# A change to a kernel

A Trainium2 kernel in Tile for eight cores. Each change is traced through the code before it is run; then its result is given, and at the end why.

## The inputs

From the reference program:

~~~python
kernel_name = 'mk_adaln_ffn_d1_seqx_r8_603a12'
~~~

The reference program's inputs, by name, type and shape, before any split over the cores:

~~~text
x: bfloat16 [128, 32, 512]
cond_128: bfloat16 [128, 128]
L0_cond_W0: bfloat16 [128, 128]
L0_cond_b0: bfloat16 [128]
L0_cond_W1: bfloat16 [128, 128]
L0_cond_b1: bfloat16 [128]
L0_cond_W2: bfloat16 [128, 8]
L0_cond_b2: bfloat16 [8]
L0_cond_weight: bfloat16 [8, 32, 32, 1]
L0_cond_bias_k: bfloat16 [8, 32]
L0_ffn_w_gate: bfloat16 [1376, 512]
L0_ffn_w_up: bfloat16 [1376, 512]
L0_ffn_w_down: bfloat16 [512, 1376]
~~~

## The kernel

This version passes the check below.

~~~python
import contextlib
import concourse.bass as bass
import concourse.tile as tile
from concourse import dve_ops, mybir
F32 = mybir.dt.float32
BF16 = mybir.dt.bfloat16
F16 = mybir.dt.float16
U16 = mybir.dt.uint16
I32 = mybir.dt.int32
ALU = mybir.AluOpType
ACTF = mybir.ActivationFunctionType
AX = mybir.AxisListType
GROUPS = [list(range(8))]
THIRDS = ((0, 16), (16, 16), (32, 11))
def input_shard_spec():
    eight = ("core_a", "core_b", "hbm")
    return {
        "x": (eight, None, None),
        "cond_128": (eight, None),
        "L0_ffn_w_down": (eight, None),
    }
class Plan:
    HOP = 180
    SAME = {"DVE": 125, "ACT": 60, "POOL": 60}
    def __init__(self):
        self.ops, self.last_w, self.readers = [], {}, {}
    def op(self, eng, dur, fn, r=(), w=(), pr=0.0, lat=0):
        deps = set()
        for k in r:
            if k in self.last_w:
                deps.add(self.last_w[k])
        for k in w:
            if k in self.last_w:
                deps.add(self.last_w[k])
            deps.update(self.readers.get(k, ()))
        i = len(self.ops)
        self.ops.append((eng, dur, fn, deps, pr, lat))
        for k in w:
            self.last_w[k] = i
            self.readers[k] = []
        for k in r:
            self.readers.setdefault(k, []).append(i)
    def place(self):
        lanes, when = {}, {}
        def put(i):
            if i in when:
                return
            eng, dur, fn, deps, pr, lat = self.ops[i]
            ready = 0
            for d in deps:
                put(d)
                e2, d2, l2 = self.ops[d][0], self.ops[d][1], self.ops[d][5]
                ready = max(ready, when[d] + d2 + l2 + (self.SAME.get(eng, 0) if e2 == eng else self.HOP))
            lane = lanes.setdefault(eng, [])
            t = ready
            for a, b in lane:
                if t + dur <= a:
                    break
                t = max(t, b)
            lane.append((t, t + dur))
            lane.sort()
            when[i] = t
        for i in sorted(range(len(self.ops)), key=lambda i: (self.ops[i][4], i)):
            put(i)
        return when
    def emit(self):
        when = self.place()
        for i in sorted(when, key=lambda i: (when[i], i)):
            self.ops[i][2]()
def kernel(tc, ins, outs):
    nc = tc.nc
    x, cond = ins["x"], ins["cond_128"]
    W0, b0, W1, b1 = (ins["L0_cond_" + n] for n in ("W0", "b0", "W1", "b1"))
    W2, b2, weight, bias_k = (ins["L0_cond_" + n] for n in ("W2", "b2", "weight", "bias_k"))
    wg, wu, wd = (ins["L0_ffn_w_" + n] for n in ("gate", "up", "down"))
    out = outs[0]
    pid = nc.sync.partition_id()
    plan = Plan()
    def PE(n, fn, r, w, pr):
        plan.op("PE", n, fn, r, w, pr)
    def V(cols, fn, r, w, pr):
        plan.op("DVE", 65 + 1.04 * cols, fn, r, w, pr)
    def A(cols, fn, r, w, pr, bias=0):
        plan.op("ACT", 55 + 0.83 * cols + bias * 95, fn, r, w, pr)
    def G(cols, fn, r, w, pr):
        plan.op("POOL", max(163, 100 + 1.97 * cols), fn, r, w, pr)
    with contextlib.ExitStack() as es:
        P = es.enter_context(tc.sbuf_pool(name="persist", bufs=1))
        PS = es.enter_context(tc.psum_pool(name="psum", bufs=1))
        pg = [PS.tile([128, 512], F32, name=f"pg{i}") for i in range(4)]
        ptr = [PS.tile([128, 1024], BF16, name=f"ptr{i}") for i in range(2)]
        pd = [PS.tile([128, 512], F32, name=f"pd{i}") for i in range(2)]
        class Ring:
            def __init__(self, name, shape, dtype, n):
                self.t = [P.tile(shape, dtype, name=f"{name}{i}") for i in range(n)]
                self.i, self.name = 0, name
            def get(self):
                k = self.i % len(self.t)
                self.i += 1
                return self.t[k], f"{self.name}{k}"
        nring = 4
        R_am = Ring("am", [128, 48], F32, nring)
        R_sc = Ring("sc", [128, 48], BF16, nring)
        R_inv = Ring("inv", [128, 48], BF16, nring)
        R_q = Ring("q", [128, 512], F16, nring)
        R_xs = Ring("xs", [128, 512], F32, 2)
        R_dq = Ring("dq", [128, 512], BF16, nring)
        R_sg = Ring("sg", [128, 512], F32, 3)
        R_h = Ring("h", [128, 512], F32, 3)
        R_su = Ring("su", [128, 352], F32, 2)
        R_y = Ring("y", [128, 512], F32, 2)
        R_ob = Ring("ob", [128, 512], BF16, 4)
        nptr = [0]
        def get_ptr():
            k = nptr[0] % 2
            nptr[0] += 1
            return ptr[k], f"ptr{k}"
        gu_mine = [P.tile([128, 4, 2, 4, n], BF16, name=f"gu_mine{i}") for i, (_, n) in enumerate(THIRDS)]
        GU = [P.tile([128, 8, 4, 2, 4, n], BF16, name=f"GU{i}") for i, (_, n) in enumerate(THIRDS)]
        wd_mine = P.tile([128, 11, 64], BF16, name="wd_mine")
        WD = P.tile([128, 8, 11, 64], BF16, name="WD")
        every = [P.tile([128, 8, 512], BF16, name=f"every{s}") for s in range(3)]
        every += [P.tile([128, 8, 256], BF16, name=f"every3{c}") for c in range(2)]
        cc = es.enter_context(
            tc.collective(
                replica_groups=GROUPS,
                shared_outs=[t[:].rearrange("p r k u j g -> p r (k u j g)") for t in GU]
                + [WD[:].rearrange("p r c o -> p r (c o)")]
                + [t[:] for t in every],
                sems=9,
            )
        )
        def gather(i, dst, src, r, w, pr, us):
            def fn():
                inc = cc.remote_dma_broadcast_einops(dst, src, remote_sem=cc.sems[i], repeat="R p f -> S p R f")
                cc.wait_inc(cc.sems[i], inc, acquire=[dst])
            plan.op("POOL", 60, fn, r, w, pr, lat=us * 1000 + 1700)
        def load(eng, dst, src, w, pr, us=1.8, dur=0):
            q = {"SP": nc.sync, "ACT": nc.scalar, "POOL": nc.gpsimd}[eng]
            plan.op(eng, dur or {"SP": 390, "ACT": 390, "POOL": 540}[eng], lambda: q.dma_start(out=dst, in_=src), (), w, pr, lat=us * 1000)
        ident = P.tile([128, 128], BF16, name="ident")
        cnd = P.tile([16, 128], BF16, name="cnd")
        W0t = P.tile([128, 128], BF16, name="W0t")
        wt = P.tile([128, 3, 512], BF16, name="wt")
        b0t = P.tile([128, 1], BF16, name="b0t")
        b1t = P.tile([128, 1], BF16, name="b1t")
        W1b = P.tile([128, 128], BF16, name="W1b")
        W1t = P.tile([128, 128], F32, name="W1t")
        W2t = P.tile([128, 8], F32, name="W2t")
        b2t = P.tile([16, 8], F32, name="b2t")
        xt = P.tile([128, 4, 512], BF16, name="xt")
        wdt = P.tile([64, 1376], BF16, name="wdt")
        sel = P.tile([16, 16, 32], F32, name="sel")
        mask = P.tile([128, 4], BF16, name="mask")
        w4r = P.tile([128, 2, 4, 32], BF16, name="w4r")
        bkr = P.tile([8, 4, 32], BF16, name="bkr")
        plan.op("POOL", 950, lambda: None, (), (), -20)
        plan.op("ACT", 1300, lambda: nc.scalar.preload_act_table(ACTF.Gelu), (), ("table",), -9)
        G(128, lambda: nc.gpsimd.memset(ident[:], 1.0), (), ("ident",), -8)
        G(
            90,
            lambda: nc.gpsimd.affine_select(
                out=ident[:], in_=ident[:], compare_op=ALU.is_equal, fill=0.0, base=0, pattern=[[-1, 128]], channel_multiplier=1
            ),
            ("ident",),
            ("ident",),
            -8,
        )
        wv = [w[:, :].rearrange("(i r) h -> r i h", r=8) for w in (wg, wu)]
        def load_rows(ti, pr):
            n = 64 if ti < 2 else 44
            for u in range(2):
                load(
                    "SP",
                    wt[n * u : n * u + n, ti, :],
                    wv[u][bass.ds(pid, 1), 64 * ti : 64 * ti + n, :].rearrange("r i h -> (r i) h"),
                    (f"wt{ti}{u}",),
                    pr,
                    dur=550,
                )
        xv = x[:, :, :].rearrange("(s b) c h -> (b c) s h", s=4)
        plan.op("SP", 950, lambda: None, (), (), -11)
        load("ACT", cnd[:], cond[:, :], ("cnd",), -10)
        load("ACT", W0t[:], W0[:, :], ("W0t",), -10)
        load("ACT", b0t[:], b0[:].unsqueeze(1), ("b0t",), -10)
        load("ACT", W1b[:], W1[:, :], ("W1b",), -10)
        load_rows(0, -9.9)
        load("POOL", W2t[:], W2[:, :], ("W2t",), -7.8)
        load("POOL", b1t[:], b1[:].unsqueeze(1), ("b1t",), -7.8)
        load("POOL", b2t[:], b2[:].unsqueeze(0).broadcast_to([16, 8]), ("b2t",), -7.7)
        for i in range(2):
            load(
                "SP",
                w4r[:, i],
                weight[4 * i : 4 * i + 4, :, :, :].rearrange("k o i u -> (k o) (i u)").unsqueeze(1).broadcast_to([128, 4, 32]),
                (f"w4r{i}",),
                -9.85,
            )
        load("POOL", bkr[:], bias_k[:, :].unsqueeze(1).broadcast_to([8, 4, 32]), ("bkr",), -7.6)
        load_rows(1, -9.8)
        load("SP", xt[:, 0], xv[:, 0], ("xt0",), -9.7)
        load_rows(2, -9.4)
        load("SP", xt[:, 1:4], xv[:, 1:4], ("xt1", "xt2", "xt3"), -9.3, us=3)
        load("SP", wdt[:], wd[:, :], ("wdt",), -9.2)
        V(
            512,
            lambda: nc.vector.tensor_copy(sel[:], ident[:16, :16].unsqueeze(2).broadcast_to([16, 16, 32])),
            ("ident",),
            ("sel",),
            -7.5,
        )
        G(4, lambda: nc.gpsimd.memset(mask[:], 0.0), (), ("mask",), -7.5)
        for b in range(4):
            G(1, lambda b=b: nc.gpsimd.memset(mask[32 * b : 32 * b + 32, b : b + 1], 1.0), (), ("mask",), -7.5)
        G(64, lambda: nc.gpsimd.memset(wd_mine[:, 10, :], 0.0), (), ("wd_mine",), 5)
        QMAX = 0.9375
        def scales(v, p, Gn, cols, rk, pr, fast=False):
            am, kam = R_am.get()
            sc, ksc = R_sc.get()
            inv, kinv = R_inv.get()
            hi = am[:p, :Gn].bitcast(U16).rearrange("p (n two) -> p n two", two=2)[:, :, 1]
            V(
                cols,
                lambda: nc.vector.tensor_reduce(am[:p, :Gn], v, AX.X, ALU.max, apply_absolute_value=True),
                rk,
                (kam,),
                pr,
            )
            V(
                Gn,
                lambda: nc.vector.tensor_scalar(am[:p, :Gn], am[:p, :Gn], 1e-30, 4.0, ALU.max, ALU.mult),
                (kam,),
                (kam,),
                pr,
            )
            V(
                Gn,
                lambda: nc.vector.tensor_scalar(
                    inv[:p, :Gn].bitcast(U16), hi, 0x7F80, 0x7F80, ALU.bitwise_xor, ALU.bitwise_and
                ),
                (kam,),
                (kinv,),
                pr,
            )
            T, eng = (V, nc.vector) if fast else (G, nc.gpsimd)
            T(
                Gn,
                lambda: eng.tensor_scalar(
                    sc[:p, :Gn].bitcast(U16), inv[:p, :Gn].bitcast(U16), -1.0, 254.0 * 128, ALU.mult, ALU.add
                ),
                (kinv,),
                (ksc,),
                pr + 0.001,
            )
            return (sc[:p, :Gn], ksc), (inv[:p, :Gn], kinv)
        def scaled(dst, src, inv):
            nc.vector.custom_op(dve_ops.TENSOR_MUL_SAT, out=dst, in0=src, in1=inv, s0=QMAX, s1=-QMAX)
        MAGIC = 1.5 * 2.0**30
        def quantise(v, q_in, q_out, dq_out, bcast, p, Gn, cols, rk, dqk, pr, dq_in=None, dq_bcast=None):
            (sc, ksc), (inv, kinv) = scales(v, p, Gn, cols, rk, pr)
            qt, kq, qflat = q_out
            V(cols, lambda: scaled(qt, q_in, bcast(inv)), tuple(rk) + (kinv,), (kq,), pr)
            V(
                cols / 4,
                lambda: nc.vector.tensor_scalar(
                    qflat.bitcast(U16), qflat.bitcast(U16), MAGIC, MAGIC, ALU.add, ALU.subtract
                ),
                (kq,),
                (kq,),
                pr,
            )
            qd = qt if dq_in is None else dq_in
            bcd = bcast if dq_bcast is None else dq_bcast
            G(cols, lambda: nc.gpsimd.tensor_tensor(dq_out, qd, bcd(sc), ALU.mult), (kq, ksc), (dqk,), pr)
        MAGIC32 = 1.5 * 2.0**43
        def quantise_y(src, ky, dq, kdq, pr, fast):
            (sc, ksc), (inv, kinv) = scales(src[:].rearrange("p (g j) -> p g j", j=32), 128, 16, 512, (ky,), pr, fast)
            xs, kxs = R_xs.get()
            t, kt = R_q.get()
            V(
                260,
                lambda: nc.vector.tensor_scalar(xs[:].bitcast(I32), src[:].bitcast(I32), MAGIC32, MAGIC32, ALU.add, ALU.subtract),
                (ky,),
                (kxs,),
                pr,
            )
            V(
                512,
                lambda: scaled(jg(t[:], 16), xs[:].rearrange("p (g j) -> p j g", j=32), spread16(inv)),
                (kxs, kinv),
                (kt,),
                pr,
            )
            V(
                128,
                lambda: nc.vector.tensor_scalar(t[:].bitcast(U16), t[:].bitcast(U16), MAGIC, MAGIC, ALU.add, ALU.subtract),
                (kt,),
                (kt,),
                pr,
            )
            T, eng = (V, nc.vector) if fast else (G, nc.gpsimd)
            T(
                256 if fast else 512,
                lambda: eng.tensor_tensor(jg(dq[:], 16), jg(t[:], 16), spread16(sc), ALU.mult),
                (kt, ksc),
                (kdq,),
                pr,
            )
        cT = P.tile([128, 16], BF16, name="cT")
        h1 = P.tile([128, 16], F32, name="h1")
        h2 = P.tile([128, 16], F32, name="h2")
        nlg = P.tile([16, 8], F32, name="nlg")
        nmx = P.tile([16, 1], F32, name="nmx")
        ex = P.tile([16, 9], F32, name="ex")
        rs = P.tile([128, 4], F32, name="rs")
        wk = P.tile([128, 33, 8], BF16, name="wk")
        AF = P.tile([128, 4, 33], F32, name="AF")
        An = P.tile([128, 4, 33], F32, name="An")
        Ahc = P.tile([128, 4, 32], BF16, name="Ahc")
        Alc = P.tile([128, 4, 32], BF16, name="Alc")
        Ah = P.tile([128, 4, 4, 32], BF16, name="Ah")
        Al = P.tile([128, 4, 4, 32], BF16, name="Al")
        prod = P.tile([128, 4, 33, 8], F32, name="prod")
        PE(70, lambda: nc.tensor.transpose(ptr[0][:, 0:16], cnd[:], ident[:16, :16]), ("cnd", "ident"), ("ptr0",), 0)
        V(16, lambda: nc.vector.tensor_copy(cT[:], ptr[0][:, 0:16]), ("ptr0",), ("cT",), 0)
        V(70, lambda: nc.vector.tensor_copy(W1t[:], W1b[:]), ("W1b", "cT"), ("W1t",), 0.1)
        PE(70, lambda: nc.tensor.matmul(pd[0][:, 0:16], W0t[:], cT[:], start=True, stop=True), ("W0t", "cT"), ("pd0",), 0)
        A(16, lambda: nc.scalar.activation(h1[:], pd[0][:, 0:16], ACTF.Gelu, bias=b0t[:]), ("pd0", "b0t", "table"), ("h1",), 0)
        PE(430, lambda: nc.tensor.matmul(pd[1][:, 0:16], W1t[:], h1[:], start=True, stop=True), ("W1t", "h1"), ("pd1",), 0)
        A(16, lambda: nc.scalar.activation(h2[:], pd[1][:, 0:16], ACTF.Gelu, bias=b1t[:]), ("pd1", "b1t", "table"), ("h2",), 0)
        plan.op("ACT", 1300, lambda: nc.scalar.preload_act_table(ACTF.Exp), ("h2",), ("table",), 0)
        PE(430, lambda: nc.tensor.matmul(pd[0][:16, 0:8], h2[:], W2t[:], start=True, stop=True), ("W2t", "h2"), ("pd0",), 0)
        V(
            8,
            lambda: nc.vector.tensor_tensor_reduce(
                nlg[:], pd[0][:16, 0:8], b2t[:], scale=-1.0, scalar=3.0e38, op0=ALU.add, op1=ALU.min, accum_out=nmx[:]
            ),
            ("pd0", "b2t"),
            ("nlg", "nmx"),
            0,
        )
        A(
            8,
            lambda: nc.scalar.activation(ex[:, 0:8], nlg[:], ACTF.Exp, bias=nmx[:], scale=-1.0, accum_out=ex[:, 8:9]),
            ("nlg", "nmx", "table"),
            ("ex",),
            0,
        )
        psw = ptr[1][:].rearrange("p (k o) -> p k o", o=32)
        for t in range(2):
            PE(
                130,
                lambda t=t: nc.tensor.transpose(
                    psw[:, 4 * t : 4 * t + 4, :].rearrange("p k o -> p (k o)"),
                    w4r[:, t, :, :].rearrange("p r i -> p (r i)"),
                    ident[:],
                ),
                ("w4r0", "w4r1", "ident"),
                ("ptr1",),
                -1,
            )
        PE(
            100,
            lambda: nc.tensor.transpose(ptr[1][:, 512:520], bkr[:].rearrange("k r o -> k (r o)"), ident[:8, :8]),
            ("bkr", "ident"),
            ("ptr1",),
            -1,
        )
        A(256, lambda: nc.scalar.copy(wk[:, 0:32, :], psw[:, 0:8, :].rearrange("p k o -> p o k")), ("ptr1",), ("wka",), 0)
        A(8, lambda: nc.scalar.copy(wk[:, 32, :], ptr[1][:, 512:520]), ("ptr1",), ("wkb",), 0)
        plan.op("ACT", 1300, lambda: nc.scalar.preload_act_table(ACTF.Silu), ("ex", "wka", "wkb"), ("table",), 0)
        def build_A(s0, n, bank, pr):
            ps = pd[bank][:, 0 : 9 * n].rearrange("p (s k) -> p s k", k=9)
            pk = f"pd{bank}"
            sl = slice(s0, s0 + n)
            for s in range(n):
                PE(
                    430,
                    lambda s=s: nc.tensor.matmul(
                        ps[:, s],
                        sel[:, 4 * (s0 + s) : 4 * (s0 + s) + 4, :].rearrange("q b i -> q (b i)"),
                        ex[:],
                        start=True,
                        stop=True,
                    ),
                    ("sel", "ex"),
                    (pk,),
                    pr,
                )
            if n == 1:
                ar, kar = ps, pk
                T, eng = V, nc.vector
            else:
                art = P.tile([128, n, 9], F32, name="ar")
                V(9 * n, lambda: nc.vector.tensor_copy(art[:], ps), (pk,), ("ar",), pr)
                ar, kar = art[:], "ar"
                T, eng = G, nc.gpsimd
            k = f"{s0}"
            for s in range(n):
                T(
                    264,
                    lambda s=s: eng.tensor_tensor(
                        prod[:, s0 + s], wk[:], ar[:, s, 0:8].unsqueeze(1).broadcast_to([128, 33, 8]), ALU.mult
                    ),
                    ("wka", "wkb", kar),
                    (f"prod{k}",),
                    pr,
                )
            V(n, lambda: nc.vector.reciprocal(rs[:, sl], ar[:, :, 8]), (kar,), (f"rs{k}",), pr)
            V(264 * n, lambda: nc.vector.tensor_reduce(AF[:, sl], prod[:, sl], AX.X, ALU.add), (f"prod{k}",), (f"AF{k}",), pr)
            bro = rs[:, sl].unsqueeze(2)
            T(
                33 * n,
                lambda: eng.tensor_tensor(Ahc[:, sl], AF[:, sl, 0:32], bro.broadcast_to([128, n, 32]), ALU.mult),
                (f"AF{k}", f"rs{k}"),
                (f"Ahc{k}",),
                pr,
            )
            T(
                33 * n,
                lambda: eng.tensor_tensor(An[:, sl], AF[:, sl], bro.broadcast_to([128, n, 33]), ALU.mult),
                (f"AF{k}", f"rs{k}"),
                (f"An{k}",),
                pr,
            )
            def spread(dst, src):
                nc.vector.tensor_tensor(
                    dst[:, sl],
                    src[:, sl].unsqueeze(2).broadcast_to([128, n, 4, 32]),
                    mask[:].unsqueeze(1).unsqueeze(3).broadcast_to([128, n, 4, 32]),
                    ALU.mult,
                )
            V(64 * n + 64, lambda: spread(Ah, Ahc), (f"Ahc{k}", "mask"), [f"Ah{s}" for s in range(s0, s0 + n)], pr)
            T(
                32 * n,
                lambda: eng.tensor_tensor(Alc[:, sl], An[:, sl, 0:32], Ahc[:, sl], ALU.subtract),
                (f"An{k}", f"Ahc{k}"),
                (f"Alc{k}",),
                pr,
            )
            V(64 * n + 64, lambda: spread(Al, Alc), (f"Alc{k}", "mask"), [f"Al{s}" for s in range(s0, s0 + n)], pr)
        yqT = [P.tile([128, 4, 128], BF16, name=f"yqT{s}") for s in range(4)]
        def spread16(a):
            return a.unsqueeze(1).broadcast_to([a.shape[0], 32, a.shape[1]])
        def jg(t, n):
            return t.rearrange("p (j g) -> p j g", g=n)
        def make_y(s, pr):
            yp = pd[0]
            PE(
                430 if s == 0 else 270,
                lambda: nc.tensor.matmul(yp[:], Ah[:, s].rearrange("p b o -> p (b o)"), xt[:, s, :], start=True, stop=False),
                (f"Ah{s}", f"xt{s}"),
                ("pd0",),
                pr,
            )
            PE(
                430 if s == 0 else 270,
                lambda: nc.tensor.matmul(yp[:], Al[:, s].rearrange("p b o -> p (b o)"), xt[:, s, :], start=False, stop=True),
                (f"Al{s}", f"xt{s}"),
                ("pd0",),
                pr,
            )
            ysb, ky = R_y.get()
            A(
                512,
                lambda: nc.scalar.activation(ysb[:], yp[:], ACTF.Identity, bias=An[:, s, 32:33]),
                ("pd0", "An0" if s == 0 else "An1"),
                (ky,),
                pr,
                bias=1,
            )
            dq, kdq = R_dq.get()
            quantise_y(ysb, ky, dq, kdq, pr, s == 0)
            pt, kpt = get_ptr()
            ptv = pt[:, 0:512].rearrange("p (k t) -> p k t", k=4)
            for k in range(4):
                PE(
                    75,
                    lambda k=k: nc.tensor.transpose(ptv[:, k, :], dq[:, 128 * k : 128 * k + 128], ident[:]),
                    (kdq, "ident"),
                    (kpt,),
                    pr,
                )
            A(512, lambda: nc.scalar.copy(yqT[s][:], ptv), (kpt,), (f"yqT{s}",), pr)
        def gate_up_weights(ti, pr):
            n = THIRDS[ti][1]
            p = 8 * n
            w = wt[:p, ti, :]
            q, kq = R_q.get()
            dq, kdq = R_dq.get()
            quantise(
                w.rearrange("p (g j) -> p g j", j=32),
                w.rearrange("p (g j) -> p j g", j=32),
                (jg(q[:p], 16), kq, q[:p]),
                jg(dq[:p], 16),
                spread16,
                p,
                16,
                512,
                (f"wt{ti}0", f"wt{ti}1"),
                kdq,
                pr,
            )
            pt, kpt = get_ptr()
            ptv = pt[:, 0 : 4 * p].rearrange("p (k t) -> p k t", k=4)
            for k in range(4):
                PE(
                    100,
                    lambda k=k: nc.tensor.transpose(ptv[:, k, :], dq[:p, 128 * k : 128 * k + 128], ident[:p, :p]),
                    (kdq, "ident"),
                    (kpt,),
                    pr,
                )
            A(
                4 * p,
                lambda: nc.scalar.copy(
                    gu_mine[ti][:].rearrange("p k u j g -> p (k u) g j"),
                    ptv.rearrange("p k (u g j) -> p (k u) g j", u=2, j=4),
                ),
                (kpt,),
                (f"gu_mine{ti}",),
                pr,
            )
            gather(
                ti,
                GU[ti][:].rearrange("p r k u j g -> p r (k u j g)"),
                gu_mine[ti][:].rearrange("p k u j g -> p (k u j g)"),
                (f"gu_mine{ti}",),
                (f"GU{ti}",),
                pr,
                2.9 * n / 16,
            )
        def down_weights(pr):
            p = 64
            wq = P.tile([64, 1376], F16, name="wdq8")
            wdq = P.tile([64, 1376], BF16, name="wdq")
            sc43 = {}
            pieces = []
            for i, (g0, n) in enumerate(THIRDS):
                c0, cn = 32 * g0, 32 * n
                src = wdt[:, c0 : c0 + cn]
                quantise(
                    src.rearrange("p (g e) -> p g e", e=32),
                    src.rearrange("p (g e) -> p g e", e=32),
                    (wq[:, c0 : c0 + cn].rearrange("p (g e) -> p g e", e=32), f"wdq8{i}", wq[:, c0 : c0 + cn]),
                    wdq[:, c0 : c0 + cn].rearrange("p (r j g) -> p r j g", r=8, j=4),
                    lambda a: a.unsqueeze(2).broadcast_to([a.shape[0], a.shape[1], 32]),
                    p,
                    n,
                    cn,
                    ("wdt",),
                    f"wdq{i}",
                    pr,
                    dq_in=wq[:, c0 : c0 + cn].rearrange("p (g j r) -> p r j g", j=4, r=8),
                    dq_bcast=lambda a: a.unsqueeze(1).unsqueeze(1).broadcast_to([a.shape[0], 8, 4, a.shape[1]]),
                )
            pt, kpt = get_ptr()
            ptv = pt[:, 0:704].rearrange("p (c o) -> p c o", o=64)
            for c in range(11):
                w = 128 if c < 10 else 96
                PE(
                    70,
                    lambda c=c, w=w: nc.tensor.transpose(ptv[:w, c, :], wdq[:, 128 * c : 128 * c + w], ident[:p, :p]),
                    (f"wdq{min(c // 4, 2)}", "ident"),
                    (kpt,),
                    pr,
                )
            A(640, lambda: nc.scalar.copy(wd_mine[:, 0:10], ptv[:, 0:10]), (kpt,), ("wd_mine",), pr)
            A(64, lambda: nc.scalar.copy(wd_mine[:96, 10], ptv[:96, 10]), (kpt, "wd_mine"), ("wd_mine",), pr)
            gather(
                3,
                WD[:].rearrange("p r c o -> p r (c o)"),
                wd_mine[:].rearrange("p c o -> p (c o)"),
                ("wd_mine",),
                ("WD",),
                pr,
                4.0,
            )
        npg = [0]
        HT = {}
        def gate_up(s, ti, pr):
            g0, n = THIRDS[ti]
            cols = 32 * n
            banks = []
            for u in range(2):
                k = npg[0] % 4
                npg[0] += 1
                banks.append((pg[k], f"pg{k}"))
            for u in range(2):
                dst = banks[u][0][:, 0:cols].rearrange("p (r e) -> p r e", r=8)
                def mm(u=u, dst=dst):
                    for k in range(4):
                        nc.tensor.matmul(
                            dst,
                            yqT[s][:, k, :],
                            GU[ti][:, :, k, u, :, :].rearrange("p r j g -> p r (j g)"),
                            start=(k == 0),
                            stop=(k == 3),
                        )
                PE(4 * cols / 1.95 + 20, mm, (f"yqT{s}", f"GU{ti}"), (banks[u][1],), pr)
            sg, ksg = R_sg.get()
            h, kh = R_h.get()
            q, kq = R_q.get()
            dq, kdq = R_dq.get()
            A(
                cols,
                lambda: nc.scalar.activation(sg[:, :cols], banks[0][0][:, :cols], ACTF.Silu),
                (banks[0][1], "table"),
                (ksg,),
                pr,
            )
            if ti == 2 and s < 3:
                su, ksu = R_su.get()
                A(cols, lambda: nc.scalar.copy(su[:, :cols], banks[1][0][:, :cols]), (banks[1][1],), (ksu,), pr)
                G(
                    cols,
                    lambda: nc.gpsimd.tensor_tensor(h[:, :cols], sg[:, :cols], su[:, :cols], ALU.mult),
                    (ksg, ksu),
                    (kh,),
                    pr,
                )
            else:
                V(
                    cols,
                    lambda: nc.vector.tensor_tensor(h[:, :cols], sg[:, :cols], banks[1][0][:, :cols], ALU.mult),
                    (ksg, banks[1][1]),
                    (kh,),
                    pr,
                )
            quantise(
                jg(h[:, :cols], n).rearrange("p j g -> p g j"),
                jg(h[:, :cols], n),
                (jg(q[:, :cols], n), kq, q[:, :cols]),
                jg(dq[:, :cols], n),
                spread16,
                128,
                n,
                cols,
                (kh,),
                kdq,
                pr,
            )
            ht = P.tile([128, 4, 128], BF16, name=f"ht{s}{ti}")
            HT[s, ti] = ht
            pt, kpt = get_ptr()
            ptv = pt[:, 0:512].rearrange("p (k t) -> p k t", k=4)
            nch = 4 if ti < 2 else 3
            def tr():
                for c in range(nch):
                    w = min(128, cols - 128 * c)
                    nc.tensor.transpose(ptv[:w, c, :], dq[:, 128 * c : 128 * c + w], ident[:])
            PE(75 * nch, tr, (kdq, "ident"), (kpt,), pr)
            if ti < 2:
                A(512, lambda: nc.scalar.copy(ht[:], ptv), (kpt,), (f"ht{s}{ti}",), pr)
            else:
                A(256, lambda: nc.scalar.copy(ht[:, 0:2], ptv[:, 0:2]), (kpt,), (f"ht{s}{ti}",), pr)
                A(128, lambda: nc.scalar.copy(ht[:96, 2], ptv[:96, 2]), (kpt, f"ht{s}{ti}"), (f"ht{s}{ti}",), pr)
        ov = out[:, :, :].rearrange("(r s b) c h -> s (b c) r h", r=8, s=4)
        def down(s, pr):
            for ci, (c0, w) in enumerate([(0, 512)] if s < 3 else [(0, 256), (256, 256)]):
                bank = 1 if ci == 0 else 0
                dp = pd[bank][:, 0:w]
                PE(
                    w / 1.95,
                    lambda dp=dp, c0=c0, w=w: nc.tensor.matmul(dp, ident[:], xt[:, s, c0 : c0 + w], start=True, stop=False),
                    ("ident", f"xt{s}"),
                    (f"pd{bank}",),
                    pr,
                )
                for ti in range(3):
                    def mm(ti=ti, dp=dp, w=w, c0=c0):
                        for c in range(4 * ti, min(4 * ti + 4, 11)):
                            kk = 128 if c < 10 else 96
                            nc.tensor.matmul(
                                dp.rearrange("p (t o) -> p t o", o=64),
                                HT[s, ti][:kk, c % 4, :],
                                WD[:kk, c0 // 64 : (c0 + w) // 64, c, :],
                                start=False,
                                stop=(c == 10),
                            )
                    PE((4 if ti < 2 else 3) * (w / 1.95 + 5), mm, (f"ht{s}{ti}", "WD"), (f"pd{bank}",), pr)
                ob, kob = R_ob.get()
                A(w, lambda dp=dp, ob=ob, w=w: nc.scalar.copy(ob[:, :w], dp), (f"pd{bank}",), (kob,), pr)
                gather(4 + s + ci, every[s + ci][:], ob[:, :w], (kob,), (f"every{s + ci}",), pr, 2.9 * w / 512)
                plan.op(
                    "SP",
                    400,
                    lambda ci=ci, c0=c0, w=w: nc.sync.dma_start(out=ov[s][:, :, c0 : c0 + w], in_=every[s + ci][:]),
                    (f"every{s + ci}",),
                    (),
                    pr,
                    lat=4000,
                )
        for i in range(40):
            PE(
                120,
                lambda: nc.tensor.matmul(pg[3][:, 0:256], ident[:], xt[:, 0, 0:256], start=True, stop=True),
                ("ident", "xt0"),
                ("pg3",),
                9,
            )
        gate_up_weights(0, 2)
        build_A(0, 1, 1, 0)
        make_y(0, 1)
        gate_up_weights(1, 3)
        gate_up_weights(2, 4)
        build_A(1, 3, 1, 5)
        make_y(1, 6)
        gate_up(0, 0, 10)
        gate_up(0, 1, 10.1)
        down_weights(10.5)
        gate_up(0, 2, 10.2)
        for s in range(1, 4):
            if s < 3:
                make_y(s + 1, 10 * s + 10.05)
            for ti in range(3):
                gate_up(s, ti, 10 * s + 10 + 0.1 * ti)
            down(s - 1, 10 * s + 14)
        down(3, 44)
        ET = mybir.EngineType
        with tc.manual_schedule(engines={ET.PE, ET.DVE, ET.Activation, ET.Pool, ET.SP}):
            plan.emit()
~~~

## The check

Each version is built for the chip and then run in the instruction-level simulator with its race detector on. The run must end, and the outputs must be finite and agree with the reference within bounds. A version can fail by a data race, a semaphore race, a deadlock, NaN or inf, wrong values, a read of memory that it has not written, or a refusal by the build. The simulator fills memory that was never written with NaN and refuses most reads of bytes that still belong to an earlier tile. Tile gives a tile its slot at its first write; tiles of one tag take their slots in the order in which the code first writes them, while other ready work may be reordered; a deadlock over slots is found when the kernel is built. The race detector takes semaphore waits and drains, with what follows from them, as order. Queue order serves between TensorE's matmuls and transposes, except in the row-tile case below; on another engine it does not order a compute instruction's write after an earlier compute instruction's read, whatever the distance. It also counts as data races, when nothing orders them, two engines on one PSUM bank and 32-partition quadrant, reads included; two matmuls from different row tiles of one tiling mode into one bank and quadrant; and two Pool instructions in which different Q7 cores both read or both write the same 16 partitions, the cores being counted from each operand's start partition. A wait on an engine's compute instruction covers its earlier compute instructions. Most reads of SBUF or PSUM bytes last written under another tensor's name are refused, padding included.

## Change 1, to the kernel above

~~~diff
--- before.py
+++ after.py
@@ -2,6 +2,7 @@
 import concourse.bass as bass
 import concourse.tile as tile
 from concourse import dve_ops, mybir
+from concourse.libnrt import ArmIdentity, get_dma_mask_from_physical
 F32 = mybir.dt.float32
 BF16 = mybir.dt.bfloat16
 F16 = mybir.dt.float16
@@ -11,6 +12,7 @@
 ACTF = mybir.ActivationFunctionType
 AX = mybir.AxisListType
 GROUPS = [list(range(8))]
+CORES = {(a.node_id_4, a.logical): a for a in (ArmIdentity(k, n=512) for k in range(512))}
 THIRDS = ((0, 16), (16, 16), (32, 11))
 def input_shard_spec():
     eight = ("core_a", "core_b", "hbm")
@@ -40,28 +42,62 @@
             self.readers[k] = []
         for k in r:
             self.readers.setdefault(k, []).append(i)
+    def lag(self, d, i):
+        same = self.ops[d][0] == self.ops[i][0]
+        return self.ops[d][5] + (self.SAME.get(self.ops[i][0], 0) if same else self.HOP)
     def place(self):
-        lanes, when = {}, {}
-        def put(i):
-            if i in when:
-                return
-            eng, dur, fn, deps, pr, lat = self.ops[i]
-            ready = 0
-            for d in deps:
-                put(d)
-                e2, d2, l2 = self.ops[d][0], self.ops[d][1], self.ops[d][5]
-                ready = max(ready, when[d] + d2 + l2 + (self.SAME.get(eng, 0) if e2 == eng else self.HOP))
-            lane = lanes.setdefault(eng, [])
-            t = ready
-            for a, b in lane:
-                if t + dur <= a:
+        ops, n = self.ops, len(self.ops)
+        succ = [[] for _ in ops]
+        for i, o in enumerate(ops):
+            for d in o[3]:
+                succ[d].append(i)
+        rest = [0] * n
+        for i in range(n - 1, -1, -1):
+            rest[i] = ops[i][1] + max([self.lag(i, j) + rest[j] for j in succ[i]], default=ops[i][5])
+        rank = [(0, o[4], i) if o[4] < 2 else (1, -rest[i], i) for i, o in enumerate(ops)]
+        lanes = {o[0]: [] for o in ops}
+        now = dict.fromkeys(lanes, 0)
+        when = {}
+        def ready(i):
+            return max([when[d] + ops[d][1] + self.lag(d, i) for d in ops[i][3]], default=0)
+        def gap(i, t):
+            for a, b in lanes[ops[i][0]]:
+                if t + ops[i][1] <= a:
                     break
                 t = max(t, b)
-            lane.append((t, t + dur))
-            lane.sort()
+            return t
+        def book(i, t):
             when[i] = t
-        for i in sorted(range(len(self.ops)), key=lambda i: (self.ops[i][4], i)):
-            put(i)
+            lanes[ops[i][0]].append((t, t + ops[i][1]))
+            lanes[ops[i][0]].sort()
+        def put(i):
+            if i not in when:
+                for d in ops[i][3]:
+                    put(d)
+                book(i, gap(i, ready(i)))
+        for i in sorted(range(n), key=lambda i: rank[i]):
+            if rank[i][0] == 0:
+                put(i)
+        missing = [sum(d not in when for d in o[3]) for o in ops]
+        waiting = {e: {i: ready(i) for i, o in enumerate(ops) if o[0] == e and i not in when and not missing[i]} for e in lanes}
+        while any(waiting.values()):
+            best = None
+            for e, w in waiting.items():
+                at = {i: gap(i, max(now[e], t)) for i, t in w.items()}
+                if at:
+                    first = min(at.values())
+                    i = min((i for i in at if at[i] <= first + 20), key=lambda i: rank[i])
+                    if best is None or at[i] < best[0]:
+                        best = (at[i], i, e)
+            t, i, e = best
+            del waiting[e][i]
+            book(i, t)
+            now[e] = t
+            for j in succ[i]:
+                if j not in when:
+                    missing[j] -= 1
+                    if not missing[j]:
+                        waiting[ops[j][0]][j] = ready(j)
         return when
     def emit(self):
         when = self.place()
@@ -98,17 +134,17 @@
                 k = self.i % len(self.t)
                 self.i += 1
                 return self.t[k], f"{self.name}{k}"
-        nring = 4
+        nring = 6
         R_am = Ring("am", [128, 48], F32, nring)
         R_sc = Ring("sc", [128, 48], BF16, nring)
         R_inv = Ring("inv", [128, 48], BF16, nring)
         R_q = Ring("q", [128, 512], F16, nring)
         R_xs = Ring("xs", [128, 512], F32, 2)
         R_dq = Ring("dq", [128, 512], BF16, nring)
-        R_sg = Ring("sg", [128, 512], F32, 3)
-        R_h = Ring("h", [128, 512], F32, 3)
+        R_sg = Ring("sg", [128, 512], F32, 4)
+        R_h = Ring("h", [128, 512], F32, 4)
         R_su = Ring("su", [128, 352], F32, 2)
-        R_y = Ring("y", [128, 512], F32, 2)
+        R_y = Ring("y", [128, 512], F32, 3)
         R_ob = Ring("ob", [128, 512], BF16, 4)
         nptr = [0]
         def get_ptr():
@@ -134,6 +170,24 @@
             def fn():
                 inc = cc.remote_dma_broadcast_einops(dst, src, remote_sem=cc.sems[i], repeat="R p f -> S p R f")
                 cc.wait_inc(cc.sems[i], inc, acquire=[dst])
+            plan.op("POOL", 60, fn, r, w, pr, lat=us * 1000 + 1700)
+        def collect(i, dst, src, r, w, pr, us):
+            def fn():
+                for arm in tc.SwitchCoreId([mybir.EngineType.Pool]):
+                    first = arm.logical - arm.logical % 8
+                    chip = [CORES[arm.node_id_4, first + rank].pa for rank in range(8)]
+                    masks = [get_dma_mask_from_physical(pa.phys, chip[0].phys) for pa in chip]
+                    rank = arm.logical % 8
+                    cc.remote_dma(
+                        dst[:, rank, :],
+                        src,
+                        remote_sem=cc.sems[i],
+                        pid=chip[0].pnc,
+                        routing_id=chip[0].rid,
+                        dma_engine_mask=masks[rank],
+                    )
+                    if rank == 0:
+                        cc.wait_inc(cc.sems[i], sum(m.bit_count() for m in masks), acquire=[dst])
             plan.op("POOL", 60, fn, r, w, pr, lat=us * 1000 + 1700)
         def load(eng, dst, src, w, pr, us=1.8, dur=0):
             q = {"SP": nc.sync, "ACT": nc.scalar, "POOL": nc.gpsimd}[eng]
@@ -167,26 +221,23 @@
             -8,
         )
         wv = [w[:, :].rearrange("(i r) h -> r i h", r=8) for w in (wg, wu)]
-        def load_rows(ti, pr):
-            n = 64 if ti < 2 else 44
-            for u in range(2):
-                load(
-                    "SP",
-                    wt[n * u : n * u + n, ti, :],
-                    wv[u][bass.ds(pid, 1), 64 * ti : 64 * ti + n, :].rearrange("r i h -> (r i) h"),
-                    (f"wt{ti}{u}",),
-                    pr,
-                    dur=550,
-                )
         xv = x[:, :, :].rearrange("(s b) c h -> (b c) s h", s=4)
         plan.op("SP", 950, lambda: None, (), (), -11)
         load("ACT", cnd[:], cond[:, :], ("cnd",), -10)
         load("ACT", W0t[:], W0[:, :], ("W0t",), -10)
-        load("ACT", b0t[:], b0[:].unsqueeze(1), ("b0t",), -10)
         load("ACT", W1b[:], W1[:, :], ("W1b",), -10)
-        load_rows(0, -9.9)
+        for u in range(2):
+            load(
+                "SP",
+                wt[64 * u : 64 * u + 64, 0:2, :],
+                wv[u][bass.ds(pid, 1), 0:128, :].rearrange("r (t i) h -> (r i) t h", t=2),
+                (f"wt0{u}", f"wt1{u}"),
+                -9.9,
+                dur=550,
+            )
+        load("POOL", b0t[:], b0[:].unsqueeze(1), ("b0t",), -9)
+        load("POOL", b1t[:], b1[:].unsqueeze(1), ("b1t",), -7.9)
         load("POOL", W2t[:], W2[:, :], ("W2t",), -7.8)
-        load("POOL", b1t[:], b1[:].unsqueeze(1), ("b1t",), -7.8)
         load("POOL", b2t[:], b2[:].unsqueeze(0).broadcast_to([16, 8]), ("b2t",), -7.7)
         for i in range(2):
             load(
@@ -197,9 +248,15 @@
                 -9.85,
             )
         load("POOL", bkr[:], bias_k[:, :].unsqueeze(1).broadcast_to([8, 4, 32]), ("bkr",), -7.6)
-        load_rows(1, -9.8)
         load("SP", xt[:, 0], xv[:, 0], ("xt0",), -9.7)
-        load_rows(2, -9.4)
+        for u in range(2):
+            load(
+                "SP",
+                wt[44 * u : 44 * u + 44, 2, :],
+                wv[u][bass.ds(pid, 1), 128:172, :].rearrange("r i h -> (r i) h"),
+                (f"wt2{u}",),
+                -9.4,
+            )
         load("SP", xt[:, 1:4], xv[:, 1:4], ("xt1", "xt2", "xt3"), -9.3, us=3)
         load("SP", wdt[:], wd[:, :], ("wdt",), -9.2)
         V(
@@ -656,17 +713,13 @@
                 A(256, lambda: nc.scalar.copy(ht[:, 0:2], ptv[:, 0:2]), (kpt,), (f"ht{s}{ti}",), pr)
                 A(128, lambda: nc.scalar.copy(ht[:96, 2], ptv[:96, 2]), (kpt, f"ht{s}{ti}"), (f"ht{s}{ti}",), pr)
         ov = out[:, :, :].rearrange("(r s b) c h -> s (b c) r h", r=8, s=4)
+        def store(s, ci, c0, w):
+            with tc.If(pid == 0):
+                nc.sync.dma_start(out=ov[s][:, :, c0 : c0 + w], in_=every[s + ci][:])
         def down(s, pr):
             for ci, (c0, w) in enumerate([(0, 512)] if s < 3 else [(0, 256), (256, 256)]):
                 bank = 1 if ci == 0 else 0
                 dp = pd[bank][:, 0:w]
-                PE(
-                    w / 1.95,
-                    lambda dp=dp, c0=c0, w=w: nc.tensor.matmul(dp, ident[:], xt[:, s, c0 : c0 + w], start=True, stop=False),
-                    ("ident", f"xt{s}"),
-                    (f"pd{bank}",),
-                    pr,
-                )
                 for ti in range(3):
                     def mm(ti=ti, dp=dp, w=w, c0=c0):
                         for c in range(4 * ti, min(4 * ti + 4, 11)):
@@ -675,25 +728,33 @@
                                 dp.rearrange("p (t o) -> p t o", o=64),
                                 HT[s, ti][:kk, c % 4, :],
                                 WD[:kk, c0 // 64 : (c0 + w) // 64, c, :],
-                                start=False,
+                                start=(c == 0),
                                 stop=(c == 10),
                             )
                     PE((4 if ti < 2 else 3) * (w / 1.95 + 5), mm, (f"ht{s}{ti}", "WD"), (f"pd{bank}",), pr)
                 ob, kob = R_ob.get()
-                A(w, lambda dp=dp, ob=ob, w=w: nc.scalar.copy(ob[:, :w], dp), (f"pd{bank}",), (kob,), pr)
-                gather(4 + s + ci, every[s + ci][:], ob[:, :w], (kob,), (f"every{s + ci}",), pr, 2.9 * w / 512)
+                V(
+                    w,
+                    lambda dp=dp, ob=ob, c0=c0, w=w: nc.vector.tensor_tensor(ob[:, :w], dp, xt[:, s, c0 : c0 + w], ALU.add),
+                    (f"pd{bank}", f"xt{s}"),
+                    (kob,),
+                    pr,
+                )
+                (gather if s < 2 else collect)(
+                    4 + s + ci, every[s + ci][:], ob[:, :w], (kob,), (f"every{s + ci}",), pr, (2.9 if s < 2 else 0.8) * w / 512
+                )
                 plan.op(
                     "SP",
                     400,
-                    lambda ci=ci, c0=c0, w=w: nc.sync.dma_start(out=ov[s][:, :, c0 : c0 + w], in_=every[s + ci][:]),
+                    lambda ci=ci, c0=c0, w=w: store(s, ci, c0, w),
                     (f"every{s + ci}",),
                     (),
                     pr,
                     lat=4000,
                 )
-        for i in range(40):
+        for i in range(26):
             PE(
-                120,
+                220,
                 lambda: nc.tensor.matmul(pg[3][:, 0:256], ident[:], xt[:, 0, 0:256], start=True, stop=True),
                 ("ident", "xt0"),
                 ("pg3",),
~~~

### Trace

1. The hunks, in order.
   - Imports `ArmIdentity` and `get_dma_mask_from_physical`; adds the table `CORES`.
   - `Plan.place`: ops with `pr < 2` keep the old recursive `put`. The rest go through a list scheduler ranked by `rest`.
   - Rings: `nring` 4 to 6, `sg` and `h` 3 to 4, `y` 2 to 3.
   - New `collect`: point-to-point sends to rank 0 on `cc.sems[6..8]`.
   - Loads: `wt` slices 0 and 1 merge, two DMAs instead of four; slice 2 is written inline; `b0t` moves to Pool.
   - `store`: the output DMA goes under `tc.If(pid == 0)`.
   - `down`: the identity matmul goes, `start=(c == 0)`, and a VectorE add evacuates the bank; `collect` serves s = 2 and 3.
   - Warm-up matmuls: 40 become 26.

2. `place`: can an op be emitted before something it depends on? `ready` takes `when[d] + ops[d][1] + self.lag(d, i)` over all dependencies, and every duration is positive, so a dependent always has a larger time. In the first phase `put` books dependencies recursively, those with `pr >= 2` included. In the second, `missing[j]` starts as the count of unplaced dependencies and falls once per edge, since `deps` is a set. An op enters `waiting` only at zero. `emit` sorts by time, so every producer precedes its reader, and no op is lost because the graph is acyclic by index.

3. `gap(i, max(now[e], t))`: can two ops of one engine overlap or swap against a dependency? The booked time is at least the ready time and the lane is sorted after each booking. `now` only restricts the choice further. The model times only choose an order; Tile supplies the semaphores for whatever order results.

4. Rings: can a slot be overwritten early? `get` runs at plan time, so with `nring = 6` the calls use slots 0 to 5 and the seventh uses 0 again. Its write depends on the earlier readers under `am0`, `q0` or `dq0`. `R_ob` stays at 4: s = 0, 1, 2 and the first half of s = 3 take `ob0..ob3`, and the second half takes `ob0`. That write follows the s = 0 gather in the plan, and Tile sees the tile access to `ob0` as a remote-DMA source. Growth is q 2 KiB, dq 2 KiB, sg, h and y 2 KiB each, plus under 1 KiB of small rings: about 11 KiB. The big tiles are GU 22016, `every` 32768 and WD 11264 bytes, so 208 KiB is far off.

5. Merged load: do the rows match? The source is `wv[u][bass.ds(pid, 1), 0:128, :].rearrange("r (t i) h -> (r i) t h", t=2)`. Row 64t + i lands at partition 64u + i, slice t. The old code took `64 * ti : 64 * ti + n` with n = 64 to the same place. For t = 1, i = 63 it is row 127 either way. Slice 2 takes rows 128 to 171, 44 of them, at 44u. Keys `wt00, wt10` and `wt01, wt11` are both written, so both consumers depend on the load. Partitions are only in dim 0 of the SBUF side.

6. `b0t` on Pool: is it there before the first Gelu? The `h1` activation lists `b0t` in its reads. Closed by that key.

7. `down`, first trip (s = 0, bank 1): pieces ti = 0, 1, 2 run c = 0..3, 4..7, 8..10. c = 0 has `kk = 128` and M = 128 output partitions over all 512 columns, with `start=True`. The Trainium skill's PSUM page says that such a matmul clears the bits of the whole bank over the written quadrants, so stale `build_A` data is overwritten; c = 1..9 accumulate and c = 10 (`kk = 96`) stops. All three pieces write `pd1`, so no other user of that bank sits between them.
   The last trips (s = 3) use bank 1 with 256 columns, then bank 0 with `c0 // 64 = 4` to 8. Bank 0's earlier readers, the `make_y` Identity activations among them, are held by `pd0`.

8. VectorE add: `tensor_tensor(ob[:, :w], dp, xt[:, s, c0 : c0 + w], ALU.add)`. One input is PSUM, one SBUF, and the output is bf16 in SBUF; the PSUM page allows at most one tensor input from PSUM, which is met. The removed matmul added the same bf16 `xt` exactly in fp32, so values match up to summation order. The key `pd{bank}` holds off the next writer, and Tile keeps two engines off one bank.

9. `collect`, counts on core 0. For s = 2, each of eight cores sends `ob` into `dst[:, rank, :]`, `[128, 512]` each, with eight disjoint slots; s = 3 sends 256 columns to `every[3]` on sem 7, then `every[4]` on sem 8. Each sender uses `masks[rank]`, and core 0 waits for the sum of all eight bit counts. Does each sender's increment equal its bit count? That depends on `remote_dma`, whose body is not printed. The printed formula uses one mask list for both ends, and asks for the full total, so no partial arrival satisfies the wait. Each semaphore has one wait.

10. Could the asymmetric wait deadlock? Pool order is the same on all cores. Core 0 blocks in a `collect` only after its own send, and the others reach that send after gathers for which core 0 has already sent. Cores 1 to 7 do not wait for a `collect`. No cycle.

11. Could `store` read `every` early? On core 0 the acquire names `dst`, so the DMA has the wait as its writer. On other cores `tc.If(pid == 0)` skips it, so their unfilled `every2`, `every30` and `every31` are never read. Sems 6 to 8 there receive nothing and are not waited on.

12. Do cores 1 to 7 now leave `out` unwritten? Yes. Whether the check reads those copies is not among the printed lines. The body of a core switch under manual scheduling is likewise unseen.

13. Warm-up: 26 matmuls write `pg3` before its first `gate_up` user by key order.

14. Weighing. Every printed dependency, shape and bank closes. The riskiest access is the remote write into `every` on core 0, closed by `cc.wait_inc(cc.sems[i], sum(m.bit_count() for m in masks), acquire=[dst])`. The remaining doubt is the output being written by core 0 alone, which would show as unwritten output if all copies were compared. The forecast is a pass.

Verdict before the run: it passes the check (chance of passing: 69 in 100).

### Result

The version passed the check.

## Why change 1 passed

A near version read memory that it had not written, or went out of bounds:

~~~text
concourse.bass_interp.WorkerFailure: Worker process crashed during simulation: 2 (exit code 1), 3 (exit code 1), 5 (exit code 1), 8 (exit code 1)
Worker 2 raised RuntimeError: Attempt to read data for sbuf tensor every2_169 (id: 65) accessed memory that's uninitialized
(The other workers' errors are in this exception's `raised`, and on stderr.)
~~~

From that version to this one:

~~~diff
--- before.py
+++ after.py
@@ -714,4 +714,7 @@
                 A(128, lambda: nc.scalar.copy(ht[:96, 2], ptv[:96, 2]), (kpt, f"ht{s}{ti}"), (f"ht{s}{ti}",), pr)
         ov = out[:, :, :].rearrange("(r s b) c h -> s (b c) r h", r=8, s=4)
+        def store(s, ci, c0, w):
+            with tc.If(pid == 0):
+                nc.sync.dma_start(out=ov[s][:, :, c0 : c0 + w], in_=every[s + ci][:])
         def down(s, pr):
             for ci, (c0, w) in enumerate([(0, 512)] if s < 3 else [(0, 256), (256, 256)]):
@@ -744,5 +747,5 @@
                     "SP",
                     400,
-                    lambda ci=ci, c0=c0, w=w: nc.sync.dma_start(out=ov[s][:, :, c0 : c0 + w], in_=every[s + ci][:]),
+                    lambda ci=ci, c0=c0, w=w: store(s, ci, c0, w),
                     (f"every{s + ci}",),
                     (),
~~~

The easiest place to break is the output store. Change 1 sends the s = 2 and s = 3 results with `collect`, whose sends all target `chip[0]`, so `every2`, `every30` and `every31` fill only on rank 0. Any other core that reads those tiles reads bytes nobody wrote there.

`with tc.If(pid == 0):` in `store` keeps the read on rank 0. There `cc.wait_inc(cc.sems[i], sum(m.bit_count() for m in masks), acquire=[dst])` is declared inside the `rank == 0` arm. That call holds no engine itself; it makes this core's later reads of `dst` wait for the announced count, and the store comes after the join.

The near version had the same `collect` but issued `nc.sync.dma_start` unguarded on every core. Worker 2 then stopped with "Attempt to read data for sbuf tensor every2_169 (id: 65) accessed memory that's uninitialized". `every2` is the first tile filled by `collect`, since s < 2 still uses `gather`. The two versions differ only in the guard, so the guard is what prevents this.

The deciding rule, that a read of never-written SBUF is refused, comes from the check and the message. On a chip such a store would put stale bytes into that core's `out`; not run.

The trace in hindsight. Step 11 decided it: the guard keeps other cores off the unfilled tiles. Its last sentence, "Sems 6 to 8 there receive nothing and are not waited on", is false: the join after the core switch pads the other arms up to the count that the rank 0 arm announces, and every announced count is waited for at the end of the kernel. On cores 1 to 7 these semaphores gain that padding, only no remote increment.

Step 10 is false in "Core 0 blocks in a `collect` only after its own send". `wait_inc` executes nothing by default and blocks no engine; later accesses of `dst` wait. The absence of a cycle survives this. Step 4's small rings grow by 2 × (192 + 96 + 96) = 768 bytes, so "under 1 KiB" holds, and two more q and dq tiles give 2 KiB each.

Steps 9 and 12 rested on left-out lines, the increment made by `remote_dma` and which copies of `out` are compared. The pass settles both for the simulator: the announced total was met, and a store by rank 0 alone was accepted.

To carry over. When a broadcast becomes a send to one core, list every later read of the destination on the other cores, and check that each is confined to the receiving core and follows the wait's `acquire`.
